# A change to a kernel

A Trainium2 kernel in Tile for eight cores. Each change is traced through the code before it is run; then its result is given, and at the end why.

## The inputs

From the reference program:

~~~python
kernel_name = 'mk_macaron_d1_jaxref_r8_591c04'
~~~

The reference program's inputs, by name, type and shape, before any split over the cores:

~~~text
L0_attn_x: bfloat16 [4, 512, 128]
L0_attn_Wa: bfloat16 [128, 16]
L0_attn_ba: bfloat16 [16]
L0_attn_We: bfloat16 [128, 16]
L0_attn_be: bfloat16 [16]
L0_attn_Wi: bfloat16 [128, 128]
L0_attn_Wo: bfloat16 [128, 128]
L0_attn_Wv: bfloat16 [128, 128]
L0_attn_Wout: bfloat16 [128, 128]
L0_attn_chi: bfloat16 [16]
L0_attn_beta_p: bfloat16 [16]
L0_attn_iv_p: bfloat16 [16]
L0_attn_ov_p: bfloat16 [16]
L0_ffn_gate_w: bfloat16 [128, 8]
L0_ffn_Wg: bfloat16 [8, 128, 256]
L0_ffn_Wu: bfloat16 [8, 128, 256]
L0_ffn_Wd: bfloat16 [8, 256, 128]
~~~

## The kernel

This version passes the check below.

~~~python
from contextlib import ExitStack
import numpy as np
import concourse.bass as bass
import concourse.tile as tile
from concourse import mybir
from concourse.libnrt import (
    PhysicalAddress,
    get_dma_mask_from_physical,
    logical_to_physical_core_id,
    TRN2_NUM_CORES_PER_NODE as NODE,
)
BF = mybir.dt.bfloat16
F16 = mybir.dt.float16
F32 = mybir.dt.float32
ALU = mybir.AluOpType
AF = mybir.ActivationFunctionType
AX = mybir.AxisListType.X
N_ROUNDS = 5
STEP = [16.0 ** -(r + 1) for r in range(N_ROUNDS)]
SAFE = 64.0
def input_shard_spec():
    return {"L0_attn_x": (("core_a", "core_b"), None, None)}
def _consts():
    p = np.arange(128)
    j = p % 16
    c32 = np.zeros((128, 15), np.float32)
    c32[:, 0] = -j * STEP[0]
    c32[:, 1] = STEP[0] - j * STEP[1]
    for r in range(1, N_ROUNDS - 1):
        c32[:, 1 + r] = j * STEP[r] + STEP[r] - j * STEP[r + 1]
    c32[:, 5] = (j + 1) * STEP[-1]
    c32[p, 7 + p // 16] = STEP[-1]
    c16 = np.zeros((128, 3, 128), np.float16)
    c16[:, 0] = (p[:, None] // 16 == p[None, :] // 16)
    for j in p:
        c16[j, 1, j ^ 4] = -1.0 if j % 8 < 4 else 1.0
    for g in range(4):
        c16[p, 2, 16 * g + 4 * g + p // 32] = 1.0
    return c32, c16
def kernel(tc, ins, outs):
    nc = tc.nc
    out = outs[0]
    V, S, T, G = nc.vector, nc.scalar, nc.tensor, nc.gpsimd
    ET = mybir.EngineType
    def route(arm, rank):
        node = arm.logical - arm.logical % 8
        pd = logical_to_physical_core_id((node + rank) % NODE, arm.node_id_4, trn_type="TRN2")
        pa = PhysicalAddress.from_phys(pd, node_id=arm.node_id_4)
        return pa, get_dma_mask_from_physical(arm.pa.phys, pd)
    def peer_send(cc, dst, src, sem):
        n = None
        for arm in tc.SwitchCoreId([ET.Pool], n=4 * NODE):
            pa, mask = route(arm, arm.logical % 8 ^ 1)
            k = bin(mask).count("1")
            assert n in (None, k)
            n = k
            cc.remote_dma(dst, src, remote_sem=sem, pid=pa.pnc, routing_id=pa.rid, dma_engine_mask=mask)
        cc.wait_inc(sem, n, acquire=[dst])
    c32_np, c16_np = _consts()
    c32_d = nc.inline_tensor(c32_np, name="c32")
    c16_d = nc.inline_tensor(c16_np, name="c16")
    with (
        tc.sbuf_pool(name="const", bufs=1) as cp,
        tc.sbuf_pool(name="work", bufs=1) as wp,
        tc.sbuf_pool(name="rot", bufs=3) as rp,
        tc.sbuf_pool(name="probs", bufs=5) as pp,
        tc.psum_pool(name="psB", bufs=1) as pB,
        tc.psum_pool(name="psM", bufs=2) as pM,
        ExitStack() as phase,
    ):
        wrm = cp.tile([128, 512], BF, name="wrm")
        V.memset(wrm[:], 0.0)
        xb = cp.tile([128, 4, 128], BF, name="xb")
        S.preload_act_table_set("natural_log_exp_and_others")
        onesb = cp.tile([128, 128], BF, name="onesb")
        G.memset(onesb[:], 1.0)
        idb = cp.tile([128, 128], BF, name="idb")
        G.affine_select(out=idb[:], in_=onesb[:], pattern=[[-1, 128]], compare_op=ALU.is_equal, fill=0.0,
                        base=0, channel_multiplier=1)
        id16 = cp.tile([128, 128], F16, name="id16")
        G.tensor_copy(id16[:], idb[:])
        id16 = id16[:]
        id32 = cp.tile([128, 128], F32, name="id32")
        G.tensor_copy(id32[:], idb[:])
        id32 = id32[:]
        for arm in tc.SwitchCoreId([ET.SP, ET.Activation], n=4 * NODE):
            for k, eng in ((0, nc.sync), (1, nc.scalar)):
                hf = arm.logical % 2 ^ k
                eng.dma_start(
                    out=xb[:, 2 * k : 2 * k + 2],
                    in_=ins["L0_attn_x"][0, 256 * hf : 256 * hf + 256].rearrange("(p c) d -> p c d", c=2))
        gwb = cp.tile([128, 8], BF, name="gwb")
        nc.sync.dma_start(out=gwb[:], in_=ins["L0_ffn_gate_w"][:, :])
        c32 = cp.tile([128, 15], F32, name="c32s")
        c16 = cp.tile([128, 3, 128], F16, name="c16s")
        wg = cp.tile([128, 8, 256], BF, name="wg")
        wu = cp.tile([128, 8, 256], BF, name="wu")
        wd = cp.tile([128, 8, 2, 128], BF, name="wd")
        def load_experts(q):
            es = slice(4 * q, 4 * q + 4)
            nc.sync.dma_start(out=wg[:, es], in_=ins["L0_ffn_Wg"][es].rearrange("e d i -> d e i"))
            nc.sync.dma_start(out=wu[:, es], in_=ins["L0_ffn_Wu"][es].rearrange("e d i -> d e i"))
            nc.sync.dma_start(out=wd[:, es], in_=ins["L0_ffn_Wd"][es].rearrange("e (p h) d -> p e h d", h=2))
        load_experts(0)
        nc.scalar.dma_start(out=c32[:], in_=c32_d[:, :])
        nc.scalar.dma_start(out=c16[:], in_=c16_d[:, :, :])
        prm = cp.tile([128, 4], BF, name="prm")
        for i, nm in enumerate(["L0_attn_beta_p", "L0_attn_iv_p", "L0_attn_ov_p", "L0_attn_chi"]):
            src = ins[nm][:].unsqueeze(1).unsqueeze(2).to_broadcast([16, 8, 1])
            nc.sync.dma_start(out=prm[:, i : i + 1], in_=src)
        load_experts(1)
        wqk = cp.tile([128, 2, 128], BF, name="wqk")
        nc.sync.dma_start(out=wqk[:, 0], in_=ins["L0_attn_Wi"][:, :])
        nc.sync.dma_start(out=wqk[:, 1], in_=ins["L0_attn_Wo"][:, :])
        wv = cp.tile([128, 160], BF, name="wv")
        nc.sync.dma_start(out=wv[:, 0:128], in_=ins["L0_attn_Wv"][:, :])
        nc.sync.dma_start(out=wv[:, 128:144], in_=ins["L0_attn_We"][:, :])
        nc.sync.dma_start(out=wv[:, 144:160], in_=ins["L0_attn_Wa"][:, :])
        wo = cp.tile([128, 128], BF, name="wo")
        nc.sync.dma_start(out=wo[:], in_=ins["L0_attn_Wout"][:, :])
        bias = cp.tile([128, 32], BF, name="bias")
        nc.sync.dma_start(out=bias[:, 0:16], in_=ins["L0_attn_be"][:].unsqueeze(0).to_broadcast([128, 16]))
        nc.sync.dma_start(out=bias[:, 16:32], in_=ins["L0_attn_ba"][:].unsqueeze(0).to_broadcast([128, 16]))
        ones32 = cp.tile([16, 1], F32, name="ones32")
        G.memset(ones32[:], 1.0)
        blk = c16[:, 0]
        csum = cp.tile([128, 8], F32, name="csum")
        eps = cp.tile([128, 1], F32, name="eps")
        G.memset(eps[:], 1e-5)
        wqkz = cp.tile([128, 2, 16, 32], BF, name="wqkz")
        G.memset(wqkz[:], 0.0)
        va = [wp.tile([128, 2, 16, 10], F16, name=f"va{i}") for i in range(2)]
        for i in range(2):
            G.memset(va[i][:, :, :, 9:10], 1.0)
        affo = wp.tile([128, 2, 8], F32, name="affo")
        xTo = wp.tile([128, 256], F16, name="xTo")
        gath = wp.tile([128, 8, 256], BF, name="gath")
        V.memzero(gath[:])
        with tc.collective(
            replica_groups=[list(range(8))],
            shared_outs=[affo[:], xTo[:], gath[:]],
            sems=5,
        ) as cc, tc.manual_schedule(engines={ET.PE, ET.Activation, ET.DVE, ET.Pool}):
            def warm(n, cols=256):
                wps = pB.tile([128, 512], F32, name="wps", tag="at")
                for _ in range(n):
                    T.matmul(wps[:, 0:cols], lhsT=wrm[:, 0:128], rhs=wrm[:, 0:cols], start=True, stop=True)
            def warm2(n, cols):
                wps = pM.tile([128, 512], F32, name="wps", tag="m")
                for _ in range(n):
                    T.matmul(wps[:, 0:cols], lhsT=wrm[:, 0:128], rhs=wrm[:, 0:cols], start=True, stop=True)
            warm(4, 512)
            def rstd(rs, mv):
                S.activation(out=rs, in_=mv, func=AF.Ln, bias=eps[:])
                S.activation(out=rs, in_=rs, func=AF.Exp, scale=-0.5)
            def ffn(pF, x, nt, idx, nm, tail, pads):
                full = nt == 4
                st = wp.tile([128, nt, 6], F32, name="st" + nm)
                mv = wp.tile([128, nt, 2], F32, name="mv" + nm)
                rs = wp.tile([128, nt], F32, name="rs" + nm)
                xt = wp.tile([128, nt, 128], BF if full else F16, name="xt" + nm)
                n = nt // 2
                raws = [pool.tile([128, n, 128], x.dtype, name="raw", tag=tag) for pool, tag in ((pM, "m"), (pB, "y"))]
                lg = pM.tile([128, 512], F32, name="m", tag="m")
                lgv = lg[:, 0 : 8 * nt].rearrange("p (t e) -> p t e", e=8)
                for g, raw in enumerate(raws):
                    ts = range(n * g, n * g + n)
                    for t in ts:
                        T.transpose(raw[:, t - n * g], x[:, t], idx)
                    for t in ts:
                        V.bn_stats(st[:, t], x[:, t])
                    for t in ts:
                        V.bn_aggr(mv[:, t], st[:, t])
                    S.copy(xt[:, n * g : n * g + n], raw[:])
                    warm(*pads[g])
                if full:
                    T.matmul(lg[:, 32:40], lhsT=onesb[:], rhs=gwb[:], start=True, stop=True)
                    V.tensor_copy(csum[:], lg[:, 32:40])
                for t in range(nt):
                    T.matmul(lgv[:, t], lhsT=xt[:, t], rhs=gwb[:], start=True, stop=True)
                rstd(rs[:], mv[:, :, 1])
                warm(*pads[2])
                z = wp.tile([128, nt, 8], F32, name="z" + nm)
                mx = wp.tile([128, nt], F32, name="mx" + nm)
                aff = wp.tile([128, nt, 8], F32, name="aff" + nm)
                den = wp.tile([128, nt], F32, name="den" + nm)
                bc = lambda a: a.unsqueeze(2).to_broadcast([128, nt, 8])
                V.tensor_tensor(out=z[:], in0=csum[:].unsqueeze(1).to_broadcast([128, nt, 8]),
                                in1=mv[:, :, 0:1].to_broadcast([128, nt, 8]), op=ALU.mult)
                V.tensor_tensor(out=z[:], in0=lgv, in1=z[:], op=ALU.subtract)
                V.tensor_reduce(out=mx[:], in_=z[:], op=ALU.max, axis=AX)
                V.tensor_tensor(out=z[:], in0=z[:], in1=bc(mx[:]), op=ALU.subtract)
                V.tensor_tensor(out=z[:], in0=z[:], in1=bc(rs[:]), op=ALU.mult)
                S.activation(out=aff[:], in_=z[:], func=AF.Exp)
                S.preload_act_table(AF.Silu)
                xn = wp.tile([128, 2, 128], F16, name="xn" + nm)
                xps = pM.tile([128, 2, 128], F16, name="m", tag="m")
                V.tensor_scalar(out=xn[:, 0], in0=x[:, 0], scalar1=mv[:, 0, 0:1], scalar2=rs[:, 0:1],
                                op0=ALU.subtract, op1=ALU.mult)
                T.transpose(xps[:, 0], xn[:, 0], id16)
                V.tensor_scalar(out=xn[:, 1], in0=x[:, 1], scalar1=mv[:, 1, 0:1], scalar2=rs[:, 1:2],
                                op0=ALU.subtract, op1=ALU.mult)
                T.transpose(xps[:, 1], xn[:, 1], id16)
                V.tensor_reduce(out=den[:], in_=aff[:], op=ALU.add, axis=AX)
                V.reciprocal(den[:], den[:])
                x16 = wp.tile([128, 2, 128], F16, name="x16" + nm)
                rep = wp.tile([128, 4, 8, 16], F32, name="rep" + nm)
                if full:
                    def norm_rep(eng, q, n):
                        eng.tensor_tensor(out=rep[:, q : q + n], in0=aff[:, q : q + n].unsqueeze(3).to_broadcast([128, n, 8, 16]),
                                          in1=den[:, q : q + n].unsqueeze(2).unsqueeze(3).to_broadcast([128, n, 8, 16]),
                                          op=ALU.mult)
                    norm_rep(G, 3, 1)
                    V.tensor_copy(x16[:], xps[:])
                    norm_rep(V, 0, 3)
                    aff_raw, aff = aff, wp.tile([128, 2, 8], F32, name="affn" + nm)
                else:
                    V.tensor_tensor(out=aff[:], in0=aff[:], in1=bc(den[:]), op=ALU.mult)
                    peer_send(cc, affo[:], aff[:], cc.sems[2])
                    V.tensor_copy(x16[:], xps[:])
                    V.tensor_copy(rep[:, 0:2], aff[:].unsqueeze(3).to_broadcast([128, 2, 8, 16]))
                y = wp.tile([128, 2, 128, 4], F16, name="y" + nm)
                yw = wp.tile([128, 2, 128, 8], F16, name="yw" + nm)
                gus, yps, hs, sls = {}, {}, {}, {}
                def pe_gu(e, k):
                    if e > 7:
                        return
                    gus[e, k] = pF.tile([128, 2, 256], F32, name="gu", tag=f"gu{k}")
                    for hf in range(2):
                        T.matmul(gus[e, k][:, hf], lhsT=(wg, wu)[k][:, e, hf::2], rhs=x16[:].rearrange("p t n -> p (t n)"),
                                 start=True, stop=True)
                def silu(e):
                    if e > 7:
                        return
                    sls[e] = rp.tile([128, 2, 256], F16, name="sl")
                    S.activation(out=sls[e][:], in_=gus[e, 0][:], func=AF.Silu)
                def mul_h(e):
                    if e > 7:
                        return
                    hs[e] = rp.tile([128, 2, 256], F16, name="h")
                    V.tensor_tensor(out=hs[e][:], in0=sls[e][:], in1=gus[e, 1][:], op=ALU.mult)
                def pe_y(e):
                    if e < 0:
                        return
                    if e % 2 == 0:
                        pool, tag = ((pB, "y"), (pM, "m"), (pB, "at"), (pM, "m"))[e // 2]
                        yps[e // 2] = pool.tile([128, 2, 2, 128], F32, name="yp", tag=tag)
                    for t in range(2):
                        for hf in range(2):
                            T.matmul(yps[e // 2][:, e % 2, t], lhsT=hs[e][:, hf, t * 128 : (t + 1) * 128], rhs=wd[:, e, hf],
                                     start=(hf == 0), stop=(hf == 1))
                def y_out(q, t):
                    S.copy(y[:, t, :, 2 * q : 2 * q + 2].rearrange("p d e -> p e d"), yps[q][:, :, t])
                def y_weigh(q):
                    for t in range(2):
                        V.tensor_tensor(out=yw[:, t, :, 2 * q : 2 * q + 2].rearrange("p d e -> p e d"), in0=yps[q][:, :, t],
                                        in1=w16[:, t, 2 * q : 2 * q + 2].unsqueeze(2).to_broadcast([128, 2, 128]),
                                        op=ALU.mult)
                thr = wp.tile([128, N_ROUNDS], F32, name="thr" + nm)
                bas = wp.tile([128, N_ROUNDS], F32, name="bas" + nm)
                cnt = wp.tile([128, N_ROUNDS], F32, name="cnt" + nm)
                ind16 = wp.tile([128, N_ROUNDS], F16, name="ind16" + nm)
                val = wp.tile([128, 1], F32, name="val" + nm)
                junk = wp.tile([128, 512], BF, name="junk" + nm)
                cst = lambda i: c32[:, i : i + 1]
                def count(r):
                    S.activation(out=junk[:], in_=at[:], func=AF.Sign, bias=thr[:, r : r + 1] if r else cst(0),
                                 accum_out=cnt[:, r : r + 1])
                jt = pM.tile([128, 512], F32, name="m", tag="m")
                tb = jt[:, 16:24]
                def update(r):
                    c1 = cnt[:, r : r + 1]
                    if r + 1 == N_ROUNDS:
                        V.tensor_scalar(out=val[:], in0=c1, scalar1=-257.0, scalar2=bas[:, r : r + 1], op0=ALU.is_ge, op1=ALU.add)
                        T.matmul(tb, lhsT=val[:].to_broadcast([128, 128]), rhs=c32[:, 7:15], start=True, stop=True)
                        return
                    V.tensor_scalar(out=ind16[:, r : r + 1], in0=c1, scalar1=-257.0, scalar2=None, op0=ALU.is_ge)
                    T.matmul(jt[:, r : r + 1], lhsT=blk, rhs=ind16[:, r : r + 1], start=True, stop=True)
                    t1 = thr[:, r + 1 : r + 2]
                    V.scalar_tensor_tensor(out=t1, in0=jt[:, r : r + 1], scalar=-STEP[r], in1=bas[:, r : r + 1] if r else cst(1),
                                           op0=ALU.mult, op1=ALU.add)
                    if r + 2 < N_ROUNDS:
                        G.tensor_tensor(out=bas[:, r + 1 : r + 2], in0=t1, in1=cst(2 + r), op=ALU.add)
                    else:
                        G.tensor_scalar(out=bas[:, r + 1 : r + 2], in0=t1, scalar1=cst(5), scalar2=-1.0 / (16 * STEP[-1]),
                                        op0=ALU.add, op1=ALU.mult)
                w = wp.tile([128, 2, 8], F32, name="w" + nm)
                w16 = wp.tile([128, 2, 8], F16, name="w16" + nm)
                def weights():
                    V.tensor_tensor(out=w[:], in0=aff[:, 0:2], in1=tb[:, 0:8].unsqueeze(1).to_broadcast([128, 2, 8]), op=ALU.is_ge)
                    V.tensor_tensor(out=w16[:], in0=w[:], in1=aff[:, 0:2], op=ALU.mult)
                def step(k):
                    pe_gu(k + 1, 1)
                    pe_y(k - 1)
                    pe_gu(k + 2, 0)
                    silu(k + 1)
                    mul_h(k)
                def aff_T(t):
                    T.transpose(at[:, t], rep[:, t].rearrange("p e j -> p (e j)"), id32)
                def pool_weigh(q):
                    for t in range(2):
                        G.tensor_tensor(out=yw[:, t, :, 2 * q : 2 * q + 2], in0=y[:, t, :, 2 * q : 2 * q + 2],
                                        in1=w16[:, t, 2 * q : 2 * q + 2].unsqueeze(1).to_broadcast([128, 128, 2]), op=ALU.mult)
                pe_gu(0, 0)
                pe_gu(0, 1)
                at = pB.tile([128, 4, 128], F32, name="at", tag="at")
                for t in range(nt):
                    aff_T(t)
                silu(0)
                tail(-1)
                pe_gu(1, 0)
                if full:
                    V.tensor_tensor(out=aff[:], in0=aff_raw[:, 0:2], in1=den[:, 0:2].unsqueeze(2).to_broadcast([128, 2, 8]),
                                    op=ALU.mult)
                else:
                    V.tensor_copy(rep[:, 2:4], affo[:].unsqueeze(3).to_broadcast([128, 2, 8, 16]))
                    for t in range(2):
                        aff_T(2 + t)
                count(0)
                step(0)
                tail(0)
                for k in range(1, 8):
                    r = k - 1
                    if r < N_ROUNDS:
                        update(r)
                        if r + 1 < N_ROUNDS:
                            count(r + 1)
                    step(k)
                    if r == N_ROUNDS - 1:
                        weights()
                    if k in (2, 3):
                        y_out(0, k - 2)
                    if k in (4, 5):
                        y_out(1, k - 4)
                    if k == 5:
                        pool_weigh(0)
                        pool_weigh(1)
                    tail(k)
                pe_y(7)
                acc = [pF.tile([128, 128], F32, name="acc", tag=f"gu{t}") for t in range(2)]
                y_weigh(2)
                for t in range(2):
                    for e in (0, 1, 4, 5, 2, 3):
                        T.matmul(acc[t][:], lhsT=id16, rhs=yw[:, t, :, e], start=(e == 0), stop=False)
                y_weigh(3)
                for t in range(2):
                    for e in (6, 7):
                        T.matmul(acc[t][:], lhsT=id16, rhs=yw[:, t, :, e], start=False, stop=(e == 7))
                return acc
            sg = cp.tile([128, 4], F32, name="sgp")
            gain = cp.tile([128, 1], F32, name="gain")
            ang = cp.tile([128, 2], F32, name="ang")
            cs = cp.tile([128, 2], F32, name="cs")
            rot = cp.tile([128, 2, 128], F16, name="rotm")
            def side(k):
                if k == -1:
                    S.activation(out=sg[:, 0:3], in_=prm[:, 0:3], func=AF.Tanh, scale=0.5)
                    S.activation(out=sg[:, 3:4], in_=prm[:, 3:4], func=AF.Tanh)
                    G.tensor_scalar(out=ang[:, 0:1], in0=sg[:, 0:1], scalar1=-float(np.pi / 2), scalar2=0.0,
                                    op0=ALU.mult, op1=ALU.add)
                    G.tensor_scalar(out=ang[:, 1:2], in0=sg[:, 0:1], scalar1=float(np.pi / 2), scalar2=float(np.pi / 2),
                                    op0=ALU.mult, op1=ALU.add)
                if k == 0:
                    S.activation(out=cs[:], in_=ang[:], func=AF.Sin)
                    G.tensor_scalar(out=sg[:, 1:3], in0=sg[:, 1:3], scalar1=0.5, scalar2=0.5, op0=ALU.mult, op1=ALU.add)
                    G.tensor_mul(gain[:], sg[:, 1:2], sg[:, 2:3])
                    G.tensor_mul(gain[:], gain[:], sg[:, 3:4])
                if k == 1:
                    G.tensor_scalar(out=cs[:], in0=cs[:], scalar1=gain[:], scalar2=0.0, op0=ALU.mult, op1=ALU.add)
                    G.tensor_copy(wqkz[:, :, :, 0:8], wqk[:].rearrange("p a (h i) -> p a h i", i=8))
                if k in (2, 3):
                    q = k - 2
                    G.tensor_scalar(out=rot[:, q], in0=(c16[:, 1], id16)[q], scalar1=cs[:, 1 - q : 2 - q], scalar2=0.0,
                                    op0=ALU.mult, op1=ALU.add)
                if k == 4:
                    G.tensor_tensor(out=rot[:, 0], in0=rot[:, 0], in1=rot[:, 1], op=ALU.add)
                if k == 6:
                    S.preload_act_table_set("natural_log_exp_and_others")
            pF = phase.enter_context(tc.psum_pool(name="psF", bufs=2))
            acc = ffn(pF, xb, 4, idb[:], "f1", side, ((2, 256), (2, 192), (6, 256)))
            x1 = wp.tile([128, 2, 128], F32, name="x1")
            st = wp.tile([128, 2, 6], F32, name="sta")
            mv = wp.tile([128, 2, 2], F32, name="mva")
            rs = wp.tile([128, 2], F32, name="rsa")
            xn = wp.tile([128, 2, 128], F16, name="xna")
            xTt = wp.tile([128, 2, 128], F16, name="xTt")
            xT = xTt[:].rearrange("p t n -> p (t n)")
            for t in range(2):
                V.scalar_tensor_tensor(out=x1[:, t], in0=acc[t][:], scalar=0.5, in1=xb[:, t], op0=ALU.mult, op1=ALU.add)
            for t in range(2):
                V.bn_stats(st[:, t], x1[:, t])
            for t in range(2):
                V.bn_aggr(mv[:, t], st[:, t])
            rstd(rs[:], mv[:, :, 1])
            warm(7, 512)
            xps = [pool.tile([128, 128], F16, name="xps", tag=tag) for pool, tag in ((pM, "m"), (pB, "y"))]
            for t in range(2):
                V.tensor_scalar(out=xn[:, t], in0=x1[:, t], scalar1=mv[:, t, 0:1], scalar2=rs[:, t : t + 1],
                                op0=ALU.subtract, op1=ALU.mult)
                T.transpose(xps[t][:], xn[:, t], id16)
            S.copy(xTt[:, 0], xps[0][:])
            V.tensor_copy(xTt[:, 1], xps[1][:])
            phase.close()
            pA = phase.enter_context(tc.psum_pool(name="psA", bufs=2))
            peer_send(cc, xTo[:], xT, cc.sems[1])
            qT = wp.tile([128, 4, 256], F16, name="qT")
            kT = [wp.tile([128, 4, 256], F16, name=f"kT{i}") for i in range(2)]
            apr = wp.tile([128, 2, 16], F32, name="apr")
            def project(dst, which, src, gs, cpys):
                ps = pM.tile([128, 2, 256], F32, name="m", tag="m")
                for i, g in enumerate(gs):
                    T.matmul(ps[:, i], lhsT=wqkz[:, which, 4 * g : 4 * g + 4].rearrange("p h i -> p (h i)"),
                             rhs=src, start=True, stop=True)
                if len(cpys) == 1:
                    cpys[0](dst[:, gs[0] : gs[0] + 2], ps[:])
                else:
                    for i, g in enumerate(gs):
                        cpys[i](dst[:, g], ps[:, i])
            pvs, ezs = {}, {}
            def values_mm(i, src):
                n = 160 if i == 0 else 144
                ps = pB.tile([128, 512], F32, name="pv", tag="at")
                pvs[i] = pv = ps[:, 0 : 2 * n].rearrange("p (t n) -> p t n", n=n)
                for t in range(2):
                    T.matmul(pv[:, t], lhsT=src[:, t * 128 : (t + 1) * 128], rhs=wv[:, 0:n], start=True, stop=True)
                ezs[i] = ez = wp.tile([128, 2, n - 128], F32, name=f"ez{i}")
                V.tensor_tensor(out=ez[:], in0=pv[:, :, 128:n],
                                in1=bias[:, 0 : n - 128].unsqueeze(1).to_broadcast([128, 2, n - 128]), op=ALU.add)
            def values_gate(i):
                S.activation(out=ezs[i][:], in_=ezs[i][:], func=AF.Exp, scale=-1.0)
            def values_out(i):
                ez, pv = ezs[i], pvs[i]
                V.tensor_scalar(out=ez[:], in0=ez[:], scalar1=1.0, scalar2=None, op0=ALU.add)
                ex = wp.tile([128, 2, 16], F32, name=f"ex{i}")
                V.reciprocal(ex[:], ez[:, :, 0:16])
                for t in range(2):
                    V.tensor_tensor(out=va[i][:, t, :, 0:8],
                                    in0=pv[:, t, 0:128].rearrange("p (h d) -> p h d", d=8),
                                    in1=ex[:, t].unsqueeze(2).to_broadcast([128, 16, 8]), op=ALU.mult)
                G.tensor_copy(va[i][:, :, :, 8], ex[:])
                if i == 0:
                    G.tensor_scalar(out=apr[:], in0=ez[:, :, 16:32], scalar1=1e-8, scalar2=0.0, op0=ALU.mult, op1=ALU.add)
            qk = []
            for pool, tag in ((pM, "m"), (pM, "m"), (pB, "at"), (pB, "y")):
                which, g = len(qk) % 2, len(qk) // 2
                ps = pool.tile([128, 256], F32, name="qk", tag=tag)
                T.matmul(ps[:], lhsT=wqkz[:, which, 4 * g : 4 * g + 4].rearrange("p h i -> p (h i)"), rhs=xT,
                         start=True, stop=True)
                (V.tensor_copy, S.copy)[which]((qT, kT[0])[which][:, g], ps[:])
                qk.append(ps)
            av = pB.tile([128, 2, 16, 16], F32, name="av", tag="y")
            units = [(i, pr) for i in range(2) for pr in range(8)]
            sps = {}
            def scores(u):
                i, pr = units[u]
                sps[u] = sp = pA.tile([128, 2, 2, 256], F32, name="a", tag="a")
                for kt in range(2):
                    for z in range(2):
                        hd = 2 * pr + z
                        g, r = hd // 4, hd % 4
                        rows = slice(32 * r, 32 * r + 32)
                        T.matmul(sp[:, z, kt], lhsT=kT[i][rows, g, kt * 128 : (kt + 1) * 128], rhs=qT[rows, g],
                                 start=True, stop=True, tile_position=(32 * r, 0))
            def attend(u):
                i, pr = units[u]
                pe = pp.tile([128, 2, 2, 256], BF, name="pe")
                S.activation(out=pe[:], in_=sps[u][:], func=AF.Exp, scale=float(1.0 / np.sqrt(8.0)))
                return pe
            def weigh(u, pe):
                i, pr = units[u]
                for z in range(2):
                    hd = 2 * pr + z
                    for kt in range(2):
                        for qt in range(2):
                            T.matmul(av[:, qt, hd, 0:10], lhsT=pe[:, z, kt, qt * 128 : (qt + 1) * 128],
                                     rhs=va[i][:, kt, hd], start=(u == 0 and z == kt == qt == 0), stop=True,
                                     skip_group_check=True)
            sq = wp.tile([128, 3, 4, 256], F16, name="sq")
            nmx = wp.tile([128, 3, 16], F32, name="nmx")
            nm = wp.tile([16, 2], F32, name="nm")
            bad = wp.tile([16, 1], F32, name="bad")
            badi = wp.tile([1, 1], mybir.dt.int32, name="badi")
            def squares(k, src):
                V.tensor_tensor(out=sq[:, k], in0=src[:], in1=src[:], op=ALU.mult)
            def norms(k):
                ps = pM.tile([128, 512], F32, name="m", tag="m")
                nv = ps[:, 0:32].rearrange("p (t h) -> p t h", h=16)
                for t in range(2):
                    for g in range(4):
                        T.matmul(nv[:, t], lhsT=sq[:, k, g, t * 128 : (t + 1) * 128], rhs=c16[:, 2, 16 * g : 16 * g + 16],
                                 start=(g == 0), stop=(g == 3))
                V.tensor_reduce(out=nmx[:, k], in_=nv.rearrange("p t h -> p h t"), op=ALU.max, axis=AX)
            def range_flag():
                V.tensor_tensor(out=nmx[:, 1], in0=nmx[:, 1], in1=nmx[:, 2], op=ALU.max)
                ps = pM.tile([128, 512], F32, name="m", tag="m")
                for k in range(2):
                    T.transpose(ps[0:16, k * 128 : (k + 1) * 128], nmx[:, k], id32)
                V.tensor_reduce(out=nm[:], in_=ps[0:16, 0:256].rearrange("p (k t) -> p k t", k=2), op=ALU.max, axis=AX)
            def range_flag2():
                V.tensor_tensor(out=bad[:], in0=nm[:, 0:1], in1=nm[:, 1:2], op=ALU.mult)
                V.tensor_scalar(out=bad[:], in0=bad[:], scalar1=8.0 * SAFE * SAFE, scalar2=None, op0=ALU.is_le)
                V.tensor_scalar(out=bad[:], in0=bad[:], scalar1=-1.0, scalar2=1.0, op0=ALU.mult, op1=ALU.add)
            def range_flag3():
                ps = pM.tile([128, 512], F32, name="m", tag="m")
                T.matmul(ps[0:1, 0:1], lhsT=bad[:], rhs=ones32[:], start=True, stop=True)
                V.tensor_scalar(out=badi[:], in0=ps[0:1, 0:1], scalar1=0.0, scalar2=None, op0=ALU.is_gt)
            def attend_with_max(av):
                sc = float(1.0 / np.sqrt(8.0))
                av5 = av[:].rearrange("p t (g r) c -> p t g r c", r=4)
                va5 = [v[:].rearrange("p t (g r) c -> p t g r c", r=4) for v in va]
                kg = wp.tile([128, 2, 256], F16, name="kg")
                vg = wp.tile([128, 4, 4, 10], F16, name="vg")
                qm = wp.tile([128, 4, 256], F16, name="qm")
                with tc.For_i(0, 4, 1) as g:
                    one = bass.ds(g, 1)
                    for i in range(2):
                        V.tensor_copy(kg[:, i : i + 1], kT[i][:, one])
                        for kt in range(2):
                            V.tensor_copy(vg[:, 2 * i + kt].unsqueeze(1), va5[i][:, kt, one])
                    for r in range(4):
                        V.tensor_tensor(out=qm[:, r : r + 1], in0=qT[:, one],
                                        in1=c16[:, 2, r : r + 1].unsqueeze(2).to_broadcast([128, 1, 256]), op=ALU.mult)
                    sums = pM.tile([128, 2, 4, 16], F32, name="m3", tag="m")
                    for r in range(4):
                        for qt in range(2):
                            sp = pA.tile([128, 512], F32, name="s2", tag="a")
                            T.matmul(sp[:], lhsT=qm[:, r, qt * 128 : (qt + 1) * 128], rhs=kg[:].rearrange("p i n -> p (i n)"),
                                     start=True, stop=True)
                            mx = rp.tile([128, 1], F32, name="mx")
                            V.tensor_reduce(out=mx[:], in_=sp[:], op=ALU.max, axis=AX, negate=True)
                            V.tensor_scalar(out=mx[:], in0=mx[:], scalar1=sc, scalar2=None, op0=ALU.mult)
                            pq = rp.tile([128, 4, 128], F16, name="pq")
                            S.activation(out=pq[:].rearrange("p k n -> p (k n)"), in_=sp[:], func=AF.Exp, scale=sc, bias=mx[:])
                            tp = pM.tile([128, 4, 128], F16, name="m2", tag="m")
                            for k in range(4):
                                T.transpose(tp[:, k], pq[:, k], id16)
                            pk = rp.tile([128, 4, 128], F16, name="pk")
                            V.tensor_copy(pk[:], tp[:])
                            for k in range(4):
                                T.matmul(sums[:, qt, r, 0:10], lhsT=pk[:, k], rhs=vg[:, k, r],
                                         start=(r == qt == k == 0), stop=True, skip_group_check=True)
                    for qt in range(2):
                        V.tensor_copy(av5[:, qt, one, :, 0:10], sums[:, qt, :, 0:10].unsqueeze(1))
            def fold_wout():
                wop = pM.tile([128, 512], F32, name="m", tag="m")
                T.matmul(wop[:, 0:128], lhsT=rot[:, 0], rhs=wo[:], start=True, stop=True)
                V.tensor_copy(woutp[:], wop[:, 0:128])
            woutp = cp.tile([128, 128], F16, name="woutp")
            scores(0)
            project(qT, 0, xT, (2, 3), (V.tensor_copy,))
            values_mm(0, xT)
            scores(1)
            project(kT[0], 1, xT, (2, 3), (V.tensor_copy,))
            pes = {}
            done = 0
            def warm3(n, cols):
                if u == 4:
                    return
                wps = pB.tile([128, 512], F32, name="wps", tag="at")
                for _ in range(n):
                    T.matmul(wps[:, 0:cols], lhsT=wrm[:, 0:128], rhs=wrm[:, 0:cols], start=True, stop=True)
            for u in range(16):
                pes[u] = attend(u)
                if u < 14:
                    scores(u + 2)
                if u == 0:
                    values_gate(0)
                    values_out(0)
                if u == 5:
                    values_gate(1)
                    values_out(1)
                while u >= 2 and done < u and done < 2 * u - 3:
                    weigh(done, pes[done])
                    done += 1
                if u >= 3:
                    warm3(1, 512)
                if u == 2:
                    project(kT[1], 1, xTo[:], (0, 1), (V.tensor_copy,))
                if u == 3:
                    project(kT[1], 1, xTo[:], (2, 3), (V.tensor_copy,))
                if u == 4:
                    values_mm(1, xTo)
                if u == 4:
                    squares(0, qT)
                    squares(1, kT[0])
                if u == 5:
                    norms(0)
                    squares(2, kT[1])
                if u == 6:
                    norms(1)
                if u == 7:
                    norms(2)
                if u == 8:
                    range_flag()
                if u == 9:
                    range_flag2()
                    fold_wout()
                if u == 10:
                    range_flag3()
                if u == 13:
                    flag = nc.values_load(badi[:], min_val=0, max_val=1)
            weigh(15, pes[15])
            with tc.If(flag > 0, preferred_fallthrough_block=True):
                attend_with_max(av)
            dn = wp.tile([128, 2, 16], F32, name="dn")
            V.tensor_tensor(out=dn[:], in0=apr[:], in1=av[:, :, :, 9], op=ALU.mult)
            V.tensor_tensor(out=dn[:], in0=dn[:], in1=av[:, :, :, 8], op=ALU.add)
            V.reciprocal(dn[:], dn[:])
            o = wp.tile([128, 2, 16, 8], F16, name="o")
            oT = wp.tile([128, 256], F16, name="oT")
            x2 = wp.tile([128, 2, 128], F32, name="x2")
            oTp = [pool.tile([128, 128], F16, name="oTp", tag=tag) for pool, tag in ((pM, "m"), (pB, "at"))]
            for t in range(2):
                V.tensor_tensor(out=o[:, t], in0=av[:, t, :, 0:8], in1=dn[:, t].unsqueeze(2).to_broadcast([128, 16, 8]),
                                op=ALU.mult)
                T.transpose(oTp[t][:], o[:, t].rearrange("p h d -> p (h d)"), id16)
            for t in range(2):
                cols = slice(t * 128, (t + 1) * 128)
                (S.copy, V.tensor_copy)[t](oT[:, cols], oTp[t][:])
                ao = pA.tile([128, 128], F32, name="ao", tag="a")
                T.matmul(ao[:], lhsT=oT[:, cols], rhs=woutp[:], start=True, stop=True)
                V.tensor_tensor(out=x2[:, t], in0=ao[:], in1=x1[:, t], op=ALU.add)
            phase.close()
            pF = phase.enter_context(tc.psum_pool(name="psF2", bufs=2))
            acc = ffn(pF, x2, 2, id32, "f2", lambda k: None, ((1, 128), (3, 128), (7, 256)))
            xf = gath[:, 0]
            for t in range(2):
                V.scalar_tensor_tensor(out=xf[:, t * 128 : (t + 1) * 128], in0=acc[t][:], scalar=0.5, in1=x2[:, t],
                                       op0=ALU.mult, op1=ALU.add)
            n_eng = 8
            for arm in tc.SwitchCoreId([ET.Pool], n=4 * NODE):
                me = arm.logical % 8
                if me == 0:
                    cc.wait_inc(cc.sems[3], 3 * n_eng, acquire=[gath[:, 1:4]])
                    cc.wait_inc(cc.sems[4], 4 * n_eng, acquire=[gath[:, 4:8]])
                else:
                    pa, mask = route(arm, 0)
                    eng = [i for i in range(16) if mask >> i & 1][:n_eng]
                    assert len(eng) == n_eng
                    cc.remote_dma(gath[:, me], xf, remote_sem=cc.sems[3 + me // 4], pid=pa.pnc, routing_id=pa.rid,
                                  dma_engine_mask=sum(1 << i for i in eng))
        for q, eng in ((0, nc.sync), (1, nc.scalar)):
            eng.dma_start(
                out=out[2 * q : 2 * q + 2].rearrange("b (h p c) d -> p (b h) (c d)", h=2, c=2),
                in_=gath[:, 4 * q : 4 * q + 4],
            )
~~~

## The check

Each version is built for the chip and then run in the instruction-level simulator with its race detector on. The run must end, and the outputs must be finite and agree with the reference within bounds. A version can fail by a data race, a semaphore race, a deadlock, NaN or inf, wrong values, a read of memory that it has not written, or a refusal by the build. The simulator fills memory that was never written with NaN and refuses most reads of bytes that still belong to an earlier tile. Tile gives a tile its slot at its first write; tiles of one tag take their slots in the order in which the code first writes them, while other ready work may be reordered; a deadlock over slots is found when the kernel is built. The race detector takes semaphore waits and drains, with what follows from them, as order. Queue order serves between TensorE's matmuls and transposes, except in the row-tile case below; on another engine it does not order a compute instruction's write after an earlier compute instruction's read, whatever the distance. It also counts as data races, when nothing orders them, two engines on one PSUM bank and 32-partition quadrant, reads included; two matmuls from different row tiles of one tiling mode into one bank and quadrant; and two Pool instructions in which different Q7 cores both read or both write the same 16 partitions, the cores being counted from each operand's start partition. A wait on an engine's compute instruction covers its earlier compute instructions. Most reads of SBUF or PSUM bytes last written under another tensor's name are refused, padding included.

## Change 1, to the kernel above

~~~diff
--- before.py
+++ after.py
@@ -34,8 +34,7 @@
     c16[:, 0] = (p[:, None] // 16 == p[None, :] // 16)
     for j in p:
         c16[j, 1, j ^ 4] = -1.0 if j % 8 < 4 else 1.0
-    for g in range(4):
-        c16[p, 2, 16 * g + 4 * g + p // 32] = 1.0
+    c16[p, 2, p // 8] = 1.0
     return c32, c16
 def kernel(tc, ins, outs):
     nc = tc.nc
@@ -127,8 +126,6 @@
         csum = cp.tile([128, 8], F32, name="csum")
         eps = cp.tile([128, 1], F32, name="eps")
         G.memset(eps[:], 1e-5)
-        wqkz = cp.tile([128, 2, 16, 32], BF, name="wqkz")
-        G.memset(wqkz[:], 0.0)
         va = [wp.tile([128, 2, 16, 10], F16, name=f"va{i}") for i in range(2)]
         for i in range(2):
             G.memset(va[i][:, :, :, 9:10], 1.0)
@@ -367,7 +364,6 @@
                     G.tensor_mul(gain[:], gain[:], sg[:, 3:4])
                 if k == 1:
                     G.tensor_scalar(out=cs[:], in0=cs[:], scalar1=gain[:], scalar2=0.0, op0=ALU.mult, op1=ALU.add)
-                    G.tensor_copy(wqkz[:, :, :, 0:8], wqk[:].rearrange("p a (h i) -> p a h i", i=8))
                 if k in (2, 3):
                     q = k - 2
                     G.tensor_scalar(out=rot[:, q], in0=(c16[:, 1], id16)[q], scalar1=cs[:, 1 - q : 2 - q], scalar2=0.0,
@@ -403,23 +399,22 @@
             phase.close()
             pA = phase.enter_context(tc.psum_pool(name="psA", bufs=2))
             peer_send(cc, xTo[:], xT, cc.sems[1])
-            qT = wp.tile([128, 4, 256], F16, name="qT")
-            kT = [wp.tile([128, 4, 256], F16, name=f"kT{i}") for i in range(2)]
+            q16 = wp.tile([128, 256], F16, name="q16")
+            qm = wp.tile([128, 16, 256], F16, name="qm")
+            kT = wp.tile([128, 2, 256], F16, name="kT")
+            heads = c16[:, 2, 0:16]
             apr = wp.tile([128, 2, 16], F32, name="apr")
-            def project(dst, which, src, gs, cpys):
-                ps = pM.tile([128, 2, 256], F32, name="m", tag="m")
-                for i, g in enumerate(gs):
-                    T.matmul(ps[:, i], lhsT=wqkz[:, which, 4 * g : 4 * g + 4].rearrange("p h i -> p (h i)"),
-                             rhs=src, start=True, stop=True)
-                if len(cpys) == 1:
-                    cpys[0](dst[:, gs[0] : gs[0] + 2], ps[:])
-                else:
-                    for i, g in enumerate(gs):
-                        cpys[i](dst[:, g], ps[:, i])
+            def project(pool, tag, which, src):
+                ps = pool.tile([128, 256], F32, name="qk", tag=tag)
+                T.matmul(ps[:], lhsT=wqk[:, which], rhs=src, start=True, stop=True)
+                return ps
+            def mask_heads(src, h, n):
+                V.tensor_tensor(out=qm[:, h : h + n], in0=src[:].unsqueeze(1).to_broadcast([128, n, 256]),
+                                in1=heads[:, h : h + n].unsqueeze(2).to_broadcast([128, n, 256]), op=ALU.mult)
             pvs, ezs = {}, {}
             def values_mm(i, src):
                 n = 160 if i == 0 else 144
-                ps = pB.tile([128, 512], F32, name="pv", tag="at")
+                ps = (pB, pM)[i].tile([128, 512], F32, name="pv", tag=("at", "m")[i])
                 pvs[i] = pv = ps[:, 0 : 2 * n].rearrange("p (t n) -> p t n", n=n)
                 for t in range(2):
                     T.matmul(pv[:, t], lhsT=src[:, t * 128 : (t + 1) * 128], rhs=wv[:, 0:n], start=True, stop=True)
@@ -440,14 +435,13 @@
                 G.tensor_copy(va[i][:, :, :, 8], ex[:])
                 if i == 0:
                     G.tensor_scalar(out=apr[:], in0=ez[:, :, 16:32], scalar1=1e-8, scalar2=0.0, op0=ALU.mult, op1=ALU.add)
-            qk = []
-            for pool, tag in ((pM, "m"), (pM, "m"), (pB, "at"), (pB, "y")):
-                which, g = len(qk) % 2, len(qk) // 2
-                ps = pool.tile([128, 256], F32, name="qk", tag=tag)
-                T.matmul(ps[:], lhsT=wqkz[:, which, 4 * g : 4 * g + 4].rearrange("p h i -> p (h i)"), rhs=xT,
-                         start=True, stop=True)
-                (V.tensor_copy, S.copy)[which]((qT, kT[0])[which][:, g], ps[:])
-                qk.append(ps)
+            qp = project(pB, "at", 0, xT)
+            kp = project(pM, "m", 1, xT)
+            qp2 = project(pM, "m", 0, xT)
+            mask_heads(qp, 0, 2)
+            S.copy(kT[:, 0], kp[:])
+            S.copy(q16[:], qp2[:])
+            mask_heads(q16, 2, 2)
             av = pB.tile([128, 2, 16, 16], F32, name="av", tag="y")
             units = [(i, pr) for i in range(2) for pr in range(8)]
             sps = {}
@@ -455,12 +449,8 @@
                 i, pr = units[u]
                 sps[u] = sp = pA.tile([128, 2, 2, 256], F32, name="a", tag="a")
                 for kt in range(2):
-                    for z in range(2):
-                        hd = 2 * pr + z
-                        g, r = hd // 4, hd % 4
-                        rows = slice(32 * r, 32 * r + 32)
-                        T.matmul(sp[:, z, kt], lhsT=kT[i][rows, g, kt * 128 : (kt + 1) * 128], rhs=qT[rows, g],
-                                 start=True, stop=True, tile_position=(32 * r, 0))
+                    T.matmul(sp[:, kt], lhsT=kT[:, i, kt * 128 : (kt + 1) * 128],
+                             rhs=qm[:, 2 * pr : 2 * pr + 2].rearrange("p h n -> p (h n)"), start=True, stop=True)
             def attend(u):
                 i, pr = units[u]
                 pe = pp.tile([128, 2, 2, 256], BF, name="pe")
@@ -472,24 +462,23 @@
                     hd = 2 * pr + z
                     for kt in range(2):
                         for qt in range(2):
-                            T.matmul(av[:, qt, hd, 0:10], lhsT=pe[:, z, kt, qt * 128 : (qt + 1) * 128],
+                            T.matmul(av[:, qt, hd, 0:10], lhsT=pe[:, kt, z, qt * 128 : (qt + 1) * 128],
                                      rhs=va[i][:, kt, hd], start=(u == 0 and z == kt == qt == 0), stop=True,
                                      skip_group_check=True)
-            sq = wp.tile([128, 3, 4, 256], F16, name="sq")
+            sq = wp.tile([128, 3, 256], F16, name="sq")
             nmx = wp.tile([128, 3, 16], F32, name="nmx")
             nm = wp.tile([16, 2], F32, name="nm")
             bad = wp.tile([16, 1], F32, name="bad")
             badi = wp.tile([1, 1], mybir.dt.int32, name="badi")
             def squares(k, src):
-                V.tensor_tensor(out=sq[:, k], in0=src[:], in1=src[:], op=ALU.mult)
-            def norms(k):
+                V.tensor_tensor(out=sq[:, k], in0=src, in1=src, op=ALU.mult)
+            def norms():
                 ps = pM.tile([128, 512], F32, name="m", tag="m")
-                nv = ps[:, 0:32].rearrange("p (t h) -> p t h", h=16)
-                for t in range(2):
-                    for g in range(4):
-                        T.matmul(nv[:, t], lhsT=sq[:, k, g, t * 128 : (t + 1) * 128], rhs=c16[:, 2, 16 * g : 16 * g + 16],
-                                 start=(g == 0), stop=(g == 3))
-                V.tensor_reduce(out=nmx[:, k], in_=nv.rearrange("p t h -> p h t"), op=ALU.max, axis=AX)
+                nv = ps[:, 0:96].rearrange("p (k t h) -> p k t h", k=3, t=2)
+                for k in range(3):
+                    for t in range(2):
+                        T.matmul(nv[:, k, t], lhsT=sq[:, k, t * 128 : (t + 1) * 128], rhs=heads, start=True, stop=True)
+                V.tensor_reduce(out=nmx[:], in_=nv.rearrange("p k t h -> p k h t"), op=ALU.max, axis=AX)
             def range_flag():
                 V.tensor_tensor(out=nmx[:, 1], in0=nmx[:, 1], in1=nmx[:, 2], op=ALU.max)
                 ps = pM.tile([128, 512], F32, name="m", tag="m")
@@ -508,23 +497,20 @@
                 sc = float(1.0 / np.sqrt(8.0))
                 av5 = av[:].rearrange("p t (g r) c -> p t g r c", r=4)
                 va5 = [v[:].rearrange("p t (g r) c -> p t g r c", r=4) for v in va]
-                kg = wp.tile([128, 2, 256], F16, name="kg")
                 vg = wp.tile([128, 4, 4, 10], F16, name="vg")
-                qm = wp.tile([128, 4, 256], F16, name="qm")
+                qg = wp.tile([128, 4, 256], F16, name="qg")
+                qm4 = qm[:].rearrange("p (g r) n -> p g r n", r=4)
                 with tc.For_i(0, 4, 1) as g:
                     one = bass.ds(g, 1)
                     for i in range(2):
-                        V.tensor_copy(kg[:, i : i + 1], kT[i][:, one])
                         for kt in range(2):
                             V.tensor_copy(vg[:, 2 * i + kt].unsqueeze(1), va5[i][:, kt, one])
-                    for r in range(4):
-                        V.tensor_tensor(out=qm[:, r : r + 1], in0=qT[:, one],
-                                        in1=c16[:, 2, r : r + 1].unsqueeze(2).to_broadcast([128, 1, 256]), op=ALU.mult)
+                    V.tensor_copy(qg[:].unsqueeze(1), qm4[:, one])
                     sums = pM.tile([128, 2, 4, 16], F32, name="m3", tag="m")
                     for r in range(4):
                         for qt in range(2):
                             sp = pA.tile([128, 512], F32, name="s2", tag="a")
-                            T.matmul(sp[:], lhsT=qm[:, r, qt * 128 : (qt + 1) * 128], rhs=kg[:].rearrange("p i n -> p (i n)"),
+                            T.matmul(sp[:], lhsT=qg[:, r, qt * 128 : (qt + 1) * 128], rhs=kT[:].rearrange("p i n -> p (i n)"),
                                      start=True, stop=True)
                             mx = rp.tile([128, 1], F32, name="mx")
                             V.tensor_reduce(out=mx[:], in_=sp[:], op=ALU.max, axis=AX, negate=True)
@@ -545,81 +531,76 @@
                 wop = pM.tile([128, 512], F32, name="m", tag="m")
                 T.matmul(wop[:, 0:128], lhsT=rot[:, 0], rhs=wo[:], start=True, stop=True)
                 V.tensor_copy(woutp[:], wop[:, 0:128])
+            dn = wp.tile([128, 2, 16], F32, name="dn")
+            o = wp.tile([128, 2, 16, 8], F16, name="o")
+            def finish(h0, h1):
+                d = dn[:, :, h0:h1]
+                V.tensor_tensor(out=d, in0=apr[:, :, h0:h1], in1=av[:, :, h0:h1, 9], op=ALU.mult)
+                V.tensor_tensor(out=d, in0=d, in1=av[:, :, h0:h1, 8], op=ALU.add)
+                V.reciprocal(d, d)
+                for t in range(2):
+                    V.tensor_tensor(out=o[:, t, h0:h1], in0=av[:, t, h0:h1, 0:8],
+                                    in1=d[:, t].unsqueeze(2).to_broadcast([128, h1 - h0, 8]), op=ALU.mult)
             woutp = cp.tile([128, 128], F16, name="woutp")
             scores(0)
-            project(qT, 0, xT, (2, 3), (V.tensor_copy,))
             values_mm(0, xT)
+            mask_heads(q16, 4, 2)
             scores(1)
-            project(kT[0], 1, xT, (2, 3), (V.tensor_copy,))
             pes = {}
             done = 0
-            def warm3(n, cols):
-                if u == 4:
-                    return
-                wps = pB.tile([128, 512], F32, name="wps", tag="at")
-                for _ in range(n):
-                    T.matmul(wps[:, 0:cols], lhsT=wrm[:, 0:128], rhs=wrm[:, 0:cols], start=True, stop=True)
             for u in range(16):
                 pes[u] = attend(u)
                 if u < 14:
                     scores(u + 2)
-                if u == 0:
-                    values_gate(0)
-                    values_out(0)
-                if u == 5:
-                    values_gate(1)
-                    values_out(1)
                 while u >= 2 and done < u and done < 2 * u - 3:
                     weigh(done, pes[done])
                     done += 1
-                if u >= 3:
-                    warm3(1, 512)
+                if u == 1:
+                    values_gate(0)
+                    values_out(0)
+                    mask_heads(q16, 6, 2)
+                    mask_heads(q16, 8, 4)
                 if u == 2:
-                    project(kT[1], 1, xTo[:], (0, 1), (V.tensor_copy,))
+                    kp = project(pM, "m", 1, xTo[:])
+                    V.tensor_copy(kT[:, 1], kp[:])
+                    mask_heads(q16, 12, 4)
                 if u == 3:
-                    project(kT[1], 1, xTo[:], (2, 3), (V.tensor_copy,))
+                    values_mm(1, xTo)
+                    for k, src in enumerate((q16[:], kT[:, 0], kT[:, 1])):
+                        squares(k, src)
                 if u == 4:
-                    values_mm(1, xTo)
-                if u == 4:
-                    squares(0, qT)
-                    squares(1, kT[0])
+                    values_gate(1)
+                    values_out(1)
                 if u == 5:
-                    norms(0)
-                    squares(2, kT[1])
+                    norms()
                 if u == 6:
-                    norms(1)
+                    range_flag()
                 if u == 7:
-                    norms(2)
-                if u == 8:
-                    range_flag()
-                if u == 9:
                     range_flag2()
                     fold_wout()
-                if u == 10:
+                if u == 8:
                     range_flag3()
                 if u == 13:
                     flag = nc.values_load(badi[:], min_val=0, max_val=1)
+            finish(0, 14)
             weigh(15, pes[15])
+            finish(14, 16)
             with tc.If(flag > 0, preferred_fallthrough_block=True):
                 attend_with_max(av)
-            dn = wp.tile([128, 2, 16], F32, name="dn")
-            V.tensor_tensor(out=dn[:], in0=apr[:], in1=av[:, :, :, 9], op=ALU.mult)
-            V.tensor_tensor(out=dn[:], in0=dn[:], in1=av[:, :, :, 8], op=ALU.add)
-            V.reciprocal(dn[:], dn[:])
-            o = wp.tile([128, 2, 16, 8], F16, name="o")
+                finish(0, 16)
             oT = wp.tile([128, 256], F16, name="oT")
             x2 = wp.tile([128, 2, 128], F32, name="x2")
             oTp = [pool.tile([128, 128], F16, name="oTp", tag=tag) for pool, tag in ((pM, "m"), (pB, "at"))]
-            for t in range(2):
-                V.tensor_tensor(out=o[:, t], in0=av[:, t, :, 0:8], in1=dn[:, t].unsqueeze(2).to_broadcast([128, 16, 8]),
-                                op=ALU.mult)
+            ao = []
+            for t in range(2):
                 T.transpose(oTp[t][:], o[:, t].rearrange("p h d -> p (h d)"), id16)
             for t in range(2):
                 cols = slice(t * 128, (t + 1) * 128)
                 (S.copy, V.tensor_copy)[t](oT[:, cols], oTp[t][:])
-                ao = pA.tile([128, 128], F32, name="ao", tag="a")
-                T.matmul(ao[:], lhsT=oT[:, cols], rhs=woutp[:], start=True, stop=True)
-                V.tensor_tensor(out=x2[:, t], in0=ao[:], in1=x1[:, t], op=ALU.add)
+                ao.append(pA.tile([128, 128], F32, name="ao", tag="a"))
+                T.matmul(ao[t][:], lhsT=oT[:, cols], rhs=woutp[:], start=True, stop=True)
+            for t in range(2):
+                V.tensor_tensor(out=x2[:, t], in0=ao[t][:], in1=x1[:, t], op=ALU.add)
             phase.close()
             pF = phase.enter_context(tc.psum_pool(name="psF2", bufs=2))
             acc = ffn(pF, x2, 2, id32, "f2", lambda k: None, ((1, 128), (3, 128), (7, 256)))
~~~

### Trace

1. The diff, hunk by hunk.
- `c16[p, 2, p // 8] = 1.0`: mask columns 0..15 select the head of each row; `heads = c16[:, 2, 0:16]`.
- `wqkz`, its memset and its Pool copy go; `wqk` (BF, [128, 2, 128]) becomes a direct `lhsT`.
- `q16` [128,256], `qm` [128,16,256] and `kT` [128,2,256] replace `qT` and the `kT` list; `project` is rewritten and `mask_heads` is new.
- `values_mm(1)` moves from tag "at" to "m".
- The prologue `qp`, `kp`, `qp2` uses tags "at", "m", "m".
- `scores` becomes one 512-column matmul per `kt` with K=128 and no row tiles; `pe` is now indexed `[kt, z]`.
- `sq`, `norms` and `attend_with_max` are reshaped; `qg` replaces the old `qm`, and `kg` goes, `kT` being read directly.
- `finish(h0, h1)` is new; `warm3` goes; the loop schedule changes; `ao` becomes a list.

2. Mask and layout. `wqk` columns are 8 per head (the old copy read `(h i)` with i=8), so row p of q belongs to head p//8. `heads[p, h]` is 1 there only. Multiplying q by column h and contracting all 128 rows with `kT` leaves only head h. The `norms` matmul against `heads` likewise sums the squares per head. The meaning is kept.

3. Operands. `project`: `wqk` BF against xT F16, the same dtype pair as the old BF `wqkz` against xT. K=128, M=128, N=256 fp32 is 1 KiB, inside a bank. `mask_heads(qp, 0, 2)` has one PSUM input and one SBUF input; the Trainium skill's PSUM page allows a VectorE instruction at most one tensor input from PSUM, so this is legal. `sp[:, kt]` is 512 fp32, exactly one 2 KiB bank, with `rhs` of 512 columns.

4. SBUF. Removed: 2048 + 2048 + 4096 + 6144 + 1024 + 2048 bytes per partition. Added: 512 + 8192 + 1024 + 1536 + 2048. The total falls, so there is no space issue.

5. Slots. Order in "m" (2 slots): xps[0], kp, qp2, the u=2 kp, pv1 (u=3), the norms tile (u=5), range_flag, wop, range_flag3, then the If tiles, then oTp[0]. Does pv1 block anything? Its last readers are in `values_out(1)` at u=4; the norms tile at u=5 takes the slot of the u=2 kp, which `V.tensor_copy(kT[:, 1], kp[:])` has read. The slot after that is pv1's, already read. In "at": qp is read by one `mask_heads`, then pv0 follows. In "y": xps[1] is read by the copy into xTt, then av takes it. No cycle appears.

6. `kT` half 0 is written by `S.copy(kT[:, 0], kp[:])` before `scores(0)`; half 1 at u=2, before units 8.. are scored (`scores(8)` is called at u=6). `va[0]` is written by `values_out(0)` at u=1, and the first `weigh(0)` comes at u=2 (done=0 < 1). `va[1]` is written at u=4, and `weigh(8)` comes at u=9. These close.

7. Who writes `qm` before each `scores`? Unit u reads `qm[:, 2 * pr : 2 * pr + 2]`. Prologue: `mask_heads(qp, 0, 2)` writes 0..1, `mask_heads(q16, 2, 2)` writes 2..3. `scores(0)` reads 0..1: written. `mask_heads(q16, 4, 2)` writes 4..5. `scores(1)` reads 2..3: written.
- u=0: `scores(2)` reads 4..5: written.
- u=1: `attend(1)`, then `if u < 14: scores(u + 2)` calls `scores(3)`, `units[3] = (0, 3)`, reading `qm[:, 6:8]`. The line that writes them, `mask_heads(q16, 6, 2)`, stands further down the same trip, under `if u == 1:` after the `while`.

8. Could another line fill heads 6..7 first? Every writer of `qm` is a `mask_heads` call: (qp,0,2), (q16,2,2), (q16,4,2), (q16,6,2), (q16,8,4), (q16,12,4). There is no memset of `qm`. Could scheduling move the write ahead? Dependencies follow code order, so the later V write is held behind the earlier PE read, and PE and DVE are under `manual_schedule`. The read therefore precedes the write on every schedule.

9. What does the read meet? `qm` has its slot already, taken by the write of heads 0..1, so the matmul proceeds over 512 columns (heads 6 and 7, 1024 bytes per partition) that nothing wrote. "work" has `bufs=1`, and `qm` has its own name there, so no other tile supplies those bytes; they hold the NaN fill. No wait cycle forms, because the mask write only waits for that matmul. The read is ordered with the write, so it is not a race.

10. Other trips. u=2: `scores(4)` reads 8..9, written at u=1. u=4: `scores(6)` reads 12..13, written at u=2. u=6: `scores(8)` rereads 0..1; `scores(11)` at u=9 rereads 6..7, by then written. Only unit 3 is short.

11. `finish(0, 14)` reads av heads 0..13 before `weigh(15)` writes 14..15 in the same bank; Tile orders same-bank accesses by different engines within one tile. `weigh(14)` at u=15 completes heads 12..13 for the second key half and `weigh(7)` at u=8 completes heads 14..15 for the first, both earlier in code order, and unit 15 holds heads 14..15 only, so the split is right. `finish(0, 16)` inside the If recomputes `dn` and `o`. The two `ao` tiles fit the two "a" slots.

12. Ranking. The read of `qm[:, 6:8]` by `scores(3)` before `mask_heads(q16, 6, 2)` happens on every schedule, and nothing found is met earlier. It should be reported as a read of unwritten memory; were that not caught at the matmul, NaN would follow through Exp into av. The forecast is failure by an unwritten read.

Verdict before the run: it reads memory that it has not written, or goes out of bounds (chance of passing: 3 in 100).

### Result

The version read memory that it had not written, or went out of bounds.

~~~text
concourse.bass_interp.WorkerFailure: Worker process crashed during simulation: 1 (exit code 1), 2 (exit code 1), 3 (exit code 1), 4 (exit code 1), 5 (exit code 1), 6 (exit code 1), 7 (exit code 1), 8 (exit code 1)
Worker 1 raised RuntimeError: Attempt to read data for sbuf tensor qm_2029 (id: 81) accessed memory that's uninitialized
(The other workers' errors are in this exception's `raised`, and on stderr.)
~~~

## Trying a fix

Step 7 found it: the unwritten bytes of `qm_2029` are heads 6..7, which `scores(3)` reads at u=1 before `mask_heads(q16, 6, 2)`. A repair must write them earlier in code order; widening the prologue's `mask_heads(q16, 4, 2)` to four heads does so without another instruction.

~~~diff
--- before.py
+++ after.py
@@ -545,5 +545,5 @@
             scores(0)
             values_mm(0, xT)
-            mask_heads(q16, 4, 2)
+            mask_heads(q16, 4, 4)
             scores(1)
             pes = {}
@@ -559,5 +559,4 @@
                     values_gate(0)
                     values_out(0)
-                    mask_heads(q16, 6, 2)
                     mask_heads(q16, 8, 4)
                 if u == 2:
~~~

Heads 4..7 are now written before the loop, ahead of `scores(2)` and `scores(3)`; heads 8..11 still come at u=1 before `scores(4)`, and 12..15 at u=2 before `scores(6)`. `q16` is complete in the prologue, no tile or slot is added, and no wait points backwards. The remaining risk is a second fault in the reshaped code after unit 3, such as `finish` or the branch, which the stop at the matmul hid. Chance of passing: 88 in 100.

The patched version passed the check.

The pass confirms that heads 6 and 7 are written before `scores(3)` reads them and that nothing behind the first stop fails the check; the patched version was not run on a chip. The patch cures the fault. `scores(2)`, which needs heads 4 and 5 only, now waits for a mask over four heads.

## Why change 1 failed

The rule that decides the case is that a writer must precede its reader in code order; it comes from the code and the message. Before the change, the prologue's `qk` loop filled `qT` for groups 0 and 1, which hold heads 0 to 7, and `project` filled groups 2 and 3 ahead of the loop, so no query was written inside the loop.

A chip would be harmed too (not run): the code would multiply leftover SBUF bytes into the scores of heads 6 and 7 for the first key half, and `weigh(3, ...)` adds what follows from them to `av`.

The trace in hindsight. Steps 7 and 8 decided it and hold. Recounted: the removed bytes in step 4 sum to 17408 and the added ones to 13312; `weigh(0)` runs at u=2 and `weigh(8)` at u=9; units 4 to 7 find their heads written, so unit 3 alone is short. The message settles step 12's doubt whether the unwritten read is reported as such. The slot order, the `finish` split and the dropped `warm3` also stand in the patched version, and none of them failed there.

To carry over. When a buffer is filled in slices between software-pipelined reads, list for each trip which slice the read-ahead call consumes and check that its writer comes earlier in code order, within the same trip as well.
